# A change to a kernel

A Trainium2 kernel in raw Bass. Each change is traced through the code before it is run; then its result is given, and at the end why.

## The inputs

The reference program's inputs, by name, type and shape:

~~~text
L0_attn_x: float32 [8, 1024, 128]
L0_attn_W: float32 [128, 384]
L0_attn_b: float32 [384]
L0_ffn_wqkv: float32 [2, 128, 1536]
L0_ffn_q_scale: float32 [2, 64]
L0_ffn_k_scale: float32 [2, 64]
L0_ffn_wo: float32 [2, 512, 128]
L0_ffn_ln_g: float32 [2, 128]
L0_ffn_ln_b: float32 [2, 128]
L0_ffn_w1: float32 [2, 128, 682]
L0_ffn_b1: float32 [2, 682]
L0_ffn_w2: float32 [2, 341, 128]
L0_ffn_b2: float32 [2, 128]
~~~

## The kernel

This version passes the check below. Parts that the changes do not touch are left out, as marked.

~~~python
import concourse.bass as bass
from concourse import mybir
from contextlib import ExitStack
P = 128
BATCH = 8
SEQ = 1024
DIM = 128
TPB = SEQ // P
TILES = BATCH * TPB
DEPTH = 2
HEADS = 8
DH = 64
INNER = HEADS * DH
WINDOW = 64
HALF = DH // 2
# ... lines 16 to 21 left out
BANK = 512
# ... lines 23 to 25 left out
ATT_SCALE = float(DIM) ** -0.5
# ... lines 27 to 33 left out
def build_program(nc, x, W, b, wqkv, q_scale, k_scale, wo, ln_g, ln_b, w1, b1, w2, b2, xpos, out):
# ... lines 35 to 37 left out
    mm, tr = nc.tensor.matmul, nc.tensor.transpose
    with ExitStack() as ctx:
# ... lines 40 to 45 left out
        ident = sb("ident", [P, P])
# ... lines 47 to 91 left out
        w_qkv = sb("w_qkv", [P, 3 * INNER])
        w_o = sb("w_o", [P, INNER // P, DIM])
        base = sb("base", [P, TPB, 4, DH])
        tab = sb("tab", [P, TPB, 4, DH])
        qks = sb("qks", [P, 4, DH])
        w_qkv_hi = sb("w_qkv_hi", [P, 3 * INNER], f32r)
        w_qkv_lo = sb("w_qkv_lo", [P, 3 * INNER], f32r)
        hT_hi = sb("hT_hi", [P, 2, P], f32r)
        hT_lo = sb("hT_lo", [P, 2, P], f32r)
        h_in = part(2, DIM)
        sq = part(2 * INNER)
        terms = part(2, 2, INNER)
        rsum = part(2 * INNER)
        k_rot = part(INNER)
        wqT = part(2, HEADS // 2, P)
        wkT = part(HEADS // 2, 2 * P)
        part(BANK)
        wv = part(4, INNER)
        wvs = part(2, INNER)
        wprob = part(2, 4, P)
        wpT = part(2, 4, P)
        oT = part(HEADS // 2, P)
        ss = sb("ss", [P, 2, 2 * HEADS])
        rk = sb("rk", [P, HEADS])
        rq = sb("rq", [P, 2, HEADS])
        wnegmax = sb("wnegmax", [P, HEADS])
        wbias = sb("wbias", [P, HEADS])
        wrowsum = sb("wrowsum", [P, 2, HEADS])
        used[0] = 2 * DIM
        hc = part(2, GT, DIM)
        hid_tail = part(2, GT * P)
        hcT = part(GT * P)
        w_1 = sb("w_1", [P, 2 * HID])
        w_2 = sb("w_2", [P, NB, DIM])
        w_1_hi = sb("w_1_hi", [P, 2 * HID], f32r)
        w_1_lo = sb("w_1_lo", [P, 2 * HID], f32r)
        hcT_hi = sb("hcT_hi", [P, GT * P], f32r)
        hcT_lo = sb("hcT_lo", [P, GT * P], f32r)
        b_1 = sb("b_1", [P, 2, NB])
        ln_cols = sb("ln_cols", [P, 2])
        used[0] = 6 * SEQ
        gel = part(NB, GT * P)
        hid = part(2 * (NB - 1), GT * P)
        fst = sb("fst", [P, GT, 6])
        fmv = sb("fmv", [P, GT, 2])
        frs = sb("frs", [P, GT])
        used[0] = 0
        res = part(BATCH, SEQ)
        st2 = part(BATCH, TPB, 6)
        mv2 = part(BATCH, TPB, 2)
        rstd2 = part(BATCH, TPB)
        nmr2 = part(BATCH, TPB)
# ... lines 144 to 152 stand in the diff
        S = {n: sem(n) for n in names}
        def h_loaded(l, t, u):
            return S[f"h_ld{u}"], 4 * DMA * (l * (TILES // 2) + (t >> 1) + 1)
        def hi_shifted(l, t, u):
            return S[f"vs_hi{u}"], DMA * (l * (TILES // 2) + (t >> 1) + 1)
        def lo_shifted(l, t, u):
            return S[f"vs_lo{u}"], DMA * (l * (TILES // 2 - u) + (t >> 1) + 1)
        def group_loaded(l, g, u):
            return S[f"hc_ld{u}"], 4 * DMA * (l * (GROUPS // 2) + (g >> 1) + 1)
        def hidden(gu, m):
            return hid_tail[:, gu] if m == NB - 1 else hid[:, gu * (NB - 1) + m]
        def bounded(v, low, high):
            return v.with_bounds(min_val=low, max_val=high)
        def yslot(t):
            if isinstance(t, int):
                return t + t // TPB + 1
            return bounded(t + (t >> 3) + 1, 1, BATCH * (TPB + 1) - 1)
        block = ctx.enter_context(nc.Block())
        x_t = x.rearrange("b (i p) c -> b p i c", p=P)
        out_t = out.rearrange("b (i p) c -> b p i c", p=P)
        @block.sync
        def _(sp):
            sp.dma_start(w_in[:], W).then_inc(S["w_in_ld"], DMA)
            sp.dma_start(b_col[:], b[0:2 * DIM].rearrange("(s c) -> c s", s=2),
                         allow_slow_non_contiguous=True).then_inc(S["w_in_ld"], DMA)
            sp.dma_start(bv_all[:], b[2 * DIM:3 * DIM].partition_broadcast(P)).then_inc(S["w_in_ld"], DMA)
            def load(done, pairs):
                for dst, src in pairs:
                    sp.dma_start(dst, src, allow_slow_non_contiguous=True).then_inc(S[done], DMA)
            def load_attention_weights(l):
                at = bass.ds(l, 1)
                loads = [(w_qkv[:], wqkv[at].rearrange("a c n -> (a c) n")),
                         (w_o[:], wo[at].rearrange("a (k c) n -> (a c) k n", c=P))]
                for s, scale in enumerate((q_scale, k_scale)):
                    loads.append((qks[:, s, :], scale[at].rearrange("a c -> (a c)").partition_broadcast(P)))
                    loads.append((qks[:, 2 + s, :], scale[at].rearrange("a c -> (a c)").partition_broadcast(P)))
# ... lines 189 to 210 left out
            for s in (2, 3):
                for h in (0, HALF):
                    sp.dma_start(base[:, :, s, h:h + HALF], xpos[:, :, s, HALF - h:DH - h]).then_inc(S["consts"], DMA)
            def shifted(l, t, u, free=None):
                s = yslot(t)
                if free is not None:
                    sp.wait_ge(S["xt_ps"], free)
# ... lines 218 to 221 left out
            def v_shift(l, t, k, last=False):
                G, u = l * TILES + t, k % 2
                sp.wait_ge(S["v_ok"], G + 1)
# ... lines 225 to 236 left out
            for l in range(0, DEPTH):
# ... lines 238 to 250 left out
                sp.wait_ge(S["ss_ok"], (l + 1) * TILES)
# ... lines 252 to 267 left out
        def _(pool):
            pool.memset(ident[:], 0.0).then_inc(S["iota0"], 1)
# ... lines 270 to 277 left out
            pool.affine_select(out=ident[:], in_=ident[:], compare_op=ALU.not_equal, fill=1.0, base=0,
# ... lines 279 to 297 left out
            pool.sem_inc(S["zeroed"], 1)
            def rsqrt(dst, src, wait, done, n):
                pool.wait_ge(S[wait[0]], wait[1])
                pool.tensor_tensor(dst, src, eps[:, 0:n], ALU.add).then_inc(S["pool_step"], 1)
                pool.wait_ge(S["pool_step"], pstep(1))
                pool.tensor_tensor(dst, dst, half_neg[:, 0:n], ALU.pow).then_inc(S[done], 1)
            POOL_A = 2 + 3 * SLOTS
            def pstep(k):
                return pcount[0] + k
            pcount = [0]
            pool.wait_ge(S["zeroed"], 5)
            for n in range(2):
                pcount[0] = n
                rsqrt(rstd[:], mv[:, :, 1], ("n_mv", n + 1), "n_rstd", TPB)
            def slot_norms(s, u, applied):
                r, m, step = rstd3[:, u, :], nmean3[:, u, :], 2 + 3 * s
                if applied is not None:
                    pool.wait_ge(S["a_oap"], applied)
                pool.wait_ge(S["ln_mv"], s + 1)
                pool.tensor_tensor(r, mv3[:, u, :, 1], eps[:, 0:3], ALU.add).then_inc(S["pool_step"], 1)
                pool.tensor_tensor(m, mv3[:, u, :, 0], neg_one[:, 0:3], ALU.mult).then_inc(S["pool_step"], 1)
                pool.wait_ge(S["pool_step"], step + 2)
                pool.tensor_tensor(r, r, half_neg[:, 0:3], ALU.pow).then_inc(S["pool_step"], 1)
                pool.wait_ge(S["pool_step"], step + 3)
                pool.tensor_tensor(m, m, r, ALU.mult).then_inc(S["ln_rs"], 1)
            for s in range(4):
                slot_norms(s, s % 2, s - 2 if s > 2 else None)
            for p in range(2, SLOTS // 2 - 1):
                for u in range(2):
                    slot_norms(2 * p + u, u, 2 * p + u - 2)
            for s in (SLOTS - 2, SLOTS - 1):
                slot_norms(s, s % 2, min(s - 2, TILES))
            for l in range(0, DEPTH):
                def rotated(s):
                    halves = lambda a: a.rearrange("p (h two d) -> p h two d", two=2, d=HALF)
# ... lines 333 to 354 stand in the diff
                    pool.tensor_tensor(rq[:, u, :], ss[:, u, 0:HEADS], half_neg[:, 0:HEADS], ALU.pow).then_inc(S["rq_ok"], 1)
                for t in range(TILES):
                    norms(t)
                for g in range(0, GROUPS):
                    pcount[0] = POOL_A + l * GROUPS + g
                    rsqrt(frs[:], fmv[:, :, 1], ("c_mv", l * GROUPS + g + 1), "c_rs", GT)
            for n in range(BATCH + 2):
                if n < BATCH:
                    k = POOL_A + DEPTH * GROUPS + 3 * n
                    r, m = rstd2[:, n], nmr2[:, n]
                    pool.wait_ge(S["d_mv"], n + 1)
                    pool.tensor_tensor(r, mv2[:, n, :, 1], eps[:], ALU.add).then_inc(S["pool_step"], 1)
                    pool.tensor_tensor(m, mv2[:, n, :, 0], neg_one[:], ALU.mult).then_inc(S["pool_step"], 1)
                    pool.wait_ge(S["pool_step"], k + 2)
                    pool.tensor_tensor(r, r, half_neg[:, 0:TPB], ALU.pow).then_inc(S["pool_step"], 1)
                    pool.wait_ge(S["pool_step"], k + 3)
                    pool.tensor_tensor(m, m, r, ALU.mult).then_inc(S["d_rs"], 1)
                if n >= 2:
                    m, c = n - 2, slice(LAST_DVE, SEQ)
                    pool.wait_ge(S["d_app"], m + 1)
                    pool.tensor_tensor(res[:, m, c], res[:, m, c],
                                       xs[:, m * TPB:(m + 1) * TPB, :].rearrange("p i c -> p (i c)")[:, c],
                                       ALU.add).then_inc(S["d_pool"], 1)
        @block.scalar
        def _(act):
            A = act.activation
            act.wait_ge(S["zeroed"], 5)
            A(warm[:], eps[:, 0:1], ACT.Exp)
            act.wait_ge(S["a_bcol"], 1)
            def piece_out(q, u, j, ps):
                act.wait_ge(S["ch_ps"], 8 * q + j + 1)
                c = slice((j % 2) * BANK, (j % 2 + 1) * BANK)
                if j < 2:
                    done = A(xT[:, c], bank(ps), ACT.Copy)
                elif j < 4:
                    done = A(qT[:, u, c], bank(ps), ACT.Identity, bias=b_col[:, 0:1], scale=ATT_SCALE)
                else:
                    done = A(kT[:, u, c], bank(ps), ACT.Identity, bias=b_col[:, 1:2])
                done.then_inc(S["ch_a"], 1)
            def first_exps(g, i):
                n, u = (i + 1) * P, i % 2
                act.wait_ge(S["a_nm"], g + 1)
                A(prob[:, u, 0:n], PS[:, u * 2 * BANK:u * 2 * BANK + n], ACT.Exp,
                  bias=negmax[:, u:u + 1], accum_out=rowsum[:, u:u + 1]).then_inc(S["a_exp"], 1)
            def o_apply(t, i, slot):
                u = (i + 1) % 2
                act.wait_ge(S["ln_rs"], slot)
                A(o_sb[:, i % TPB, :], o_sb[:, i % TPB, :], ACT.Identity, bias=nmean3[:, u, O:O + 1],
                  scale=rstd3[:, u, O:O + 1]).then_inc(S["a_oap"], 1)
            def first_attention(bt, u, first=False, last=False):
                for i in range(TPB):
                    g = bt * TPB + i
                    act.wait_ge(S["a_pt"], g + 1)
                    n = min((i + 1) * P, BANK)
                    A(pT[:, 0:n], bank(4, n), ACT.Copy).then_inc(S["a_pt_a"], 1)
                    if not last and i < 6:
                        piece_out(bt + 1, 1 - u, i, 7)
                    if not (last and i == TPB - 1):
                        first_exps(g + 1, (i + 1) % TPB)
                    if not (first and i < 2):
                        o_apply(g - 2, (i - 2) % TPB, g)
                    act.wait_ge(S["a_rinv"], g + 1)
                    act.wait_ge(S["a_pv"], g + 1)
                    A(o_sb[:, i, :], bank(6, DIM), ACT.Copy, scale=rinv[:, i % 2:i % 2 + 1]).then_inc(S["a_o"], 1)
            for j in range(6):
                piece_out(0, 0, j, j)
            first_exps(0, 0)
            first_attention(0, 0, first=True)
            first_attention(1, 1)
            for p in range(1, BATCH // 2 - 1):
                first_attention(2 * p, 0)
                first_attention(2 * p + 1, 1)
            first_attention(BATCH - 2, 0)
            first_attention(BATCH - 1, 1, last=True)
            for t in (TILES - 2, TILES - 1):
                o_apply(t, t % TPB, t + 2)
            for l in range(0, DEPTH):
                def h_evac(t):
                    act.wait_ge(S["xt_ps"], l * TILES + t + 1)
# ... lines 434 to 443 stand in the diff
                    if not (isinstance(t, int) and t < 4):
                        act.wait_ge(S["o_ps"], G - 3)
                        act.wait_ge(*hi_shifted(l, t - 4, k % 2))
                        act.wait_ge(*lo_shifted(l, t - 4, k % 2))
                    A(wv[:, k, :], bank(2), ACT.Copy).then_inc(S["v_ok"], 1)
                def exps(t, r):
                    G, u = l * TILES + t, t % 2
                    act.wait_ge(S["nm_ok"], G + 1)
                    for g in range(HEADS // 2):
                        h = 2 * g + r
                        last = A(wprob[:, r, g, :], bank(3 + r, P, g * P), ACT.Exp, bias=wbias[:, h:h + 1], scale=rq[:, u, h:h + 1],
                                 accum_out=wrowsum[:, u, 4 * r + g:4 * r + g + 1])
                    last.then_inc(S["probs"], 1)
                def q_evac(t):
                    act.wait_ge(S["q_turned"], l * TILES + t + 1)
                    A(wqT[:, t % 2], bank(5).rearrange("p (g c) -> p g c", c=P), ACT.Copy).then_inc(S["q_t"], 1)
                def k_evac(t):
                    u = t % 2
                    act.wait_ge(S["k_turned"], l * TILES + t + 1)
# ... lines 463 to 497 stand in the diff
                    act.wait_ge(S["c_hT"], l * GROUPS + g + 1)
                    A(hcT_hi[:], hcT, ACT.Copy).then_inc(S["c_hi"], 1)
                def gelus(g, blocks):
                    for m in blocks:
                        o, n = HBLK[m]
                        act.wait_ge(S["c_g_ps"], NB * (l * GROUPS + g) + m + 1)
                        A(gel[0:n, m, :], bank(5 + m)[0:n], ACT.Gelu, bias=b_1[0:n, 1, m:m + 1]).then_inc(S["c_gel"], 1)
                act.wait_ge(S["wf_ld"], DMA * WF_LOADS * (l + 1))
                hT_evac(0)
                ot_evac(TILES - 1)
                gelus(0, range(NB))
                for g in range(1, GROUPS):
                    hT_evac(g)
                    gelus(g, range(NB))
            act.wait_ge(S["stream"], 2 * DEPTH + 1)
            for n in range(BATCH):
                act.wait_ge(S["d_rs"], n + 1)
                for i in range(TPB):
                    last = A(res[:, n, i * DIM:(i + 1) * DIM], ys[:, n * (TPB + 1) + 1 + i, :], ACT.Identity,
                             bias=nmr2[:, n, i:i + 1], scale=rstd2[:, n, i:i + 1])
                last.then_inc(S["d_app"], 1)
        @block.vector
        def _(dve):
            V = nc.vector
            def wait_then_go(semaphore, value, k=0):
                dve.wait_ge(semaphore, value)
                V.memset(carrier[:, k:k + 1], 0.0)
            def stats(dst_mv, dst_st, tiles, n, base_count, s="c_step"):
                for i in range(n):
                    last = V.bn_stats(dst_st[:, i, :], tiles(i))
                last.then_inc(S[s], 1)
                wait_then_go(S[s], base_count + 1)
                for i in range(n):
                    last = V.bn_aggr(dst_mv[:, i, :], dst_st[:, i, :])
                return last
# ... lines 533 to 536 left out
            V.tensor_copy(identb[:], ident[:]).then_inc(S["zeroed"], 1)
# ... lines 538 to 558 left out
            def attention_weights_high(n):
                dve.wait_ge(S["wa_ld"], DMA * WA_LOADS * (n + 1))
                V.tensor_copy(w_qkv_hi[:], w_qkv[:]).then_inc(S["wa_hi"], 1)
            def rotation_tables():
                V.tensor_tensor(tab[:], base[:], qks[:].unsqueeze(1).broadcast_to([P, TPB, 4, DH]),
                                ALU.mult).then_inc(S["tab_ok"], 1)
            def attention_weights_low(n):
                dve.wait_ge(S["wa_hi"], n + 1)
                V.tensor_tensor(w_qkv_lo[:], w_qkv[:], w_qkv_hi[:].bitcast(f32), ALU.subtract).then_inc(S["wa_lo"], 1)
# ... lines 568 to 644 left out
            dve.sem_inc(S["h_go"], 1)
            T, B1 = TILES, BATCH - 1
            slot_stats(0, (T - 1, TPB - 1), None, (T - 4, B1, TPB - 4))
            V.memset(wkT[:, :, 2 * P - WINDOW:], 0.0).then_inc(S["dve_step"], 1)
            V.memset(wvs[WINDOW:P, 0, :], 0.0).then_inc(S["dve_step"], 1)
            for k in (3, 2):
                x1_sum(B1, TPB - k, T - k)
            dve.wait_ge(S["ln_rs"], T)
            slot_apply(yt_(B1, TPB - 5), xt_(B1, TPB - 5), 1, Y).then_inc(S["a_y"], 1)
            slot_aggr(T, 0, (O, Y), T + 1)
            dve.wait_ge(S["dve_step"], 2)
            dve.sem_inc(S["stream"], 1)
            dve.wait_ge(S["consts"], 5 * DMA)
            rotation_tables()
            x1_sum(B1, TPB - 1, T - 1)
            dve.wait_ge(S["ln_rs"], T + 1)
            slot_apply(yt_(B1, TPB - 4), xt_(B1, TPB - 4), 0, Y).then_inc(S["a_y"], 1)
            wait_then_go(S["x1_step"], T, 1)
            for k, at in ((3, Y), (2, N), (1, O)):
                last = V.bn_stats(st3[:, 1, at, :], xt_(B1, TPB - k))
            last.then_inc(S["ln_step"], 1)
            slot_aggr(T + 1, 1, (O, N, Y), T + 2)
            attention_weights_low(0)
            dve.wait_ge(S["ln_rs"], T + 2)
            for k, at in ((3, Y), (2, N), (1, O)):
                slot_apply(yt_(B1, TPB - k), xt_(B1, TPB - k), 1, at).then_inc(S["a_y"], 1)
            dve.wait_ge(S["a_y"], TILES)
            for l in range(0, DEPTH):
                dve.wait_ge(S["tab_ok"], l + 1)
                def ff_weights():
                    dve.wait_ge(S["wf_ld"], DMA * WF_LOADS * (l + 1))
                    V.tensor_copy(w_1_hi[:], w_1[:]).then_inc(S["wf_hi"], 1)
                    dve.wait_ge(S["wf_hi"], l + 1)
                    V.tensor_tensor(w_1_lo[:], w_1[:], w_1_hi[:].bitcast(f32), ALU.subtract).then_inc(S["wf_lo"], 1)
                def h_low(t):
                    dve.wait_ge(S["h_hi"], l * TILES + t + 1)
# ... lines 681 to 693 stand in the diff
                                    bank(s).rearrange("p (h d) -> p h d", d=DH).unsqueeze(1).broadcast_to([P, 2, HEADS, DH]),
                                    tab[:, i, s::2, :].unsqueeze(2).broadcast_to([P, 2, HEADS, DH]),
                                    ALU.mult).then_inc(S["k_rot" if s else "q_rot"], 1)
                def rowmax(t):
                    G = l * TILES + t
                    dve.wait_ge(S["sc_ps"], G + 1)
                    V.tensor_reduce(wnegmax[:].rearrange("p (g r) -> p r g", r=2),
                                    PS[:, 3 * BANK:5 * BANK].rearrange("p (r g c) -> p r g c", r=2, c=P),
                                    AX.X, ALU.max, negate=True).then_inc(S["mx_ok"], 1)
                def exp_bias(t):
                    G = l * TILES + t
                    dve.wait_ge(S["mx_ok"], G + 1)
                    dve.wait_ge(S["rq_ok"], G + 1)
                    V.tensor_tensor(wbias[:], wnegmax[:], rq[:, t % 2, :], ALU.mult).then_inc(S["nm_ok"], 1)
                def probs_norm(t, r):
                    G, c, u = l * TILES + t, slice(4 * r, 4 * r + 4), t % 2
                    dve.wait_ge(S["probs"], 2 * G + r + 1)
                    wrinv = bank(3 + r, 4)
                    V.reciprocal(wrinv, wrowsum[:, u, c]).then_inc(S["rinv_ok"], 1)
                    dve.wait_ge(S["rinv_ok"], 2 * G + r + 1)
                    V.tensor_tensor(wprob[:, r], wprob[:, r], wrinv.unsqueeze(2).broadcast_to([P, 4, P]), ALU.mult).then_inc(S["pn_ok"], 1)
                def residual(t):
                    G = l * TILES + t
                    dve.wait_ge(S["wo_ps"], G + 1)
# ... lines 718 to 724 stand in the diff
                        rowmax(t)
# ... lines 726 to 739 stand in the diff
                        ff_weights()
                def group_stats(g, gu):
                    wait_then_go(*group_loaded(l, g, gu))
                    stats(fmv, fst, lambda i: hc[:, gu, i, :], GT, l * GROUPS + g).then_inc(S["c_mv"], 1)
                def group_norm(g, gu):
                    dve.wait_ge(S["c_rs"], l * GROUPS + g + 1)
                    for i in range(GT):
                        last = V.tensor_scalar(hc[:, gu, i, :], hc[:, gu, i, :], fmv[:, i, 0:1], frs[:, i:i + 1],
                                               ALU.subtract, ALU.mult)
                    last.then_inc(S["c_hn"], 1)
                def group_low(g):
                    dve.wait_ge(S["c_hi"], l * GROUPS + g + 1)
                    V.tensor_tensor(hcT_lo[:], hcT, hcT_hi[:].bitcast(f32), ALU.subtract).then_inc(S["c_lo"], 1)
                group_stats(0, 0)
                slot(TILES - 1)
                residual(TILES - 2)
                group_norm(0, 0)
                V.memset(hid_tail[64:P], 1.0).then_inc(S["ones"], 1)
                group_low(0)
                residual(TILES - 1)
                dve.wait_ge(S["updated"], (l + 1) * TILES)
                dve.wait_ge(S["ones"], l + 1)
                dve.sem_inc(S["stream"], 1)
                def gate(g, gu, m):
                    o, n = HBLK[m]
                    dve.wait_ge(S["c_gel"], NB * (l * GROUPS + g) + m + 1)
                    V.scalar_tensor_tensor(out=hidden(gu, m)[0:n], in0=bank(2 + m)[0:n], scalar=b_1[0:n, 0, m:m + 1],
                                           in1=gel[0:n, m, :], op0=ALU.add, op1=ALU.mult).then_inc(S["c_hid"], 1)
                def group_residual(g, gu, end=False):
                    G = l * GROUPS + g
                    dve.wait_ge(S["c_out_ps"], G + 1)
                    if not end:
                        dve.wait_ge(*group_loaded(l, g + 1, 1 - gu))
                    s = (g >> 1) * (TPB + 1) + 1 + gu * GT
                    if not isinstance(g, int):
                        s = bounded(s, 1, BATCH * (TPB + 1) - GT)
# ... lines 776 to 826 left out
        def _(pe):
            def three_passes(o, a_hi, a_lo, b_hi, b_lo):
                mm(o, a_hi, b_hi, start=True, stop=False)
                mm(o, a_hi, b_lo, start=False, stop=False)
                return mm(o, a_lo, b_hi, start=False, stop=True)
            pe.wait_ge(S["zeroed"], 5)
            pe.wait_ge(S["w_in_ld"], 3 * DMA)
            def piece(q, u, j, ps, alone=False):
                h = j % 2
                if j < 2:
# ... lines 837 to 839 left out
                    for i in range(4):
                        done = tr(bank(ps, P, i * P), xn[:, 4 * j + i, :], ident[:])
                elif j < 6:
# ... lines 843 to 845 left out
                    done = mm(bank(ps), w_in[:, s * DIM:(s + 1) * DIM], xT[:, h * BANK:(h + 1) * BANK],
                              start=True, stop=True)
                else:
                    if not alone:
                        pe.wait_ge(*((S["ch_v"], 2 * q + 1) if h else (S["ch_a"], 6 * q + 6)))
                    for i in range(4):
                        done = mm(bank(ps, DIM, i * DIM), xT[:, (4 * h + i) * P:(4 * h + i + 1) * P],
                                  w_in[:, 2 * DIM:3 * DIM], start=True, stop=True)
                done.then_inc(S["ch_ps"], 1)
# ... lines 855 to 863 left out
            def first_attention(bt, u, first=False, last=False):
                for i in range(TPB):
# ... lines 866 to 868 left out
                    elif not last:
                        pe.wait_ge(S["ch_a"], 6 * (bt + 1) + 6)
                        first_scores(g + 1, 0, 1 - u)
                    pe.wait_ge(S["a_exp"], g + 1)
                    for j in range(i + 1):
                        done = tr(bank(4 + j // 4, P, (j % 4) * P), prob[:, i % 2, j * P:(j + 1) * P], ident[:])
                    done.then_inc(S["a_pt"], 1)
                    if not last:
                        piece(bt + 1, 1 - u, i, 7)
                    if i == 0:
                        pe.wait_ge(S["ch_v"], 2 * bt + 2)
                    pe.wait_ge(S["a_pt_a"], g + 1)
                    if i >= 4:
                        pe.wait_ge(S["a_pt_v"], bt * 4 + i - 3)
                    if not (first and i == 0):
                        pe.wait_ge(S["a_o"], g)
                    for j in range(i + 1):
                        done = mm(bank(6, DIM), pT[:, j * P:(j + 1) * P], v_sb[:, u, j * DIM:(j + 1) * DIM],
                                  start=(j == 0), stop=(j == i))
                    done.then_inc(S["a_pv"], 1)
            for j in range(8):
                piece(0, 0, j, j, alone=True)
            pe.wait_ge(S["ch_a"], 6)
            first_scores(0, 0, 0, early=True)
            first_attention(0, 0, first=True)
            first_attention(1, 1)
            for p in range(1, BATCH // 2 - 1):
                first_attention(2 * p, 0)
                first_attention(2 * p + 1, 1)
            first_attention(BATCH - 2, 0)
            first_attention(BATCH - 1, 1, last=True)
            for l in range(0, DEPTH):
                pe.wait_ge(S["wa_lo"], l + 1)
                def xt(t):
                    G, u = l * TILES + t, t % 2
                    pe.wait_ge(*h_loaded(l, t, u))
# ... lines 905 to 923 stand in the diff
                def turn_k(t):
                    G = l * TILES + t
                    pe.wait_ge(S["k_ok"], G + 1)
                    if t + 1 < TILES:
                        pe.wait_ge(S["h_t"], G + 2)
                    for c in range(INNER // P):
# ... lines 930 to 938 stand in the diff
                    pe.wait_ge(S["pt_ok"], 2 * G + 2)
                    pe.wait_ge(*hi_shifted(l, t, u))
                    if t:
                        pe.wait_ge(*lo_shifted(l, t - 1, 1 - u))
                        pe.wait_ge(S["updated"], G)
                    for g in range(HEADS // 2):
                        for win in range(2):
                            for r in range(2):
                                h, rows = 2 * g + r, slice(r * DH, (r + 1) * DH)
                                q = slice(win * WINDOW, (win + 1) * WINDOW)
                                keys = wv[:, k, h * DH:(h + 1) * DH] if win else wvs[:, u, h * DH:(h + 1) * DH]
                                last = mm(bank(7, P, g * P)[rows, q], keys, wpT[:, r, g, q], start=True, stop=True)
                    last.then_inc(S["o_ps"], 1)
                def wscores(t):
                    G, u = l * TILES + t, t % 2
# ... lines 954 to 960 stand in the diff
                        kind = 0 if win or u else 2 if t % TPB == 0 else 1
                        mm(bank(3 + r)[q], identb[rows, rows], band[rows, kind, :], start=True, stop=False)
                    for g in range(HEADS // 2):
                        for win, r, q, rows in tiles:
                            if win:
                                keys = wkT[rows, g, u * P:(u + 1) * P]
                            elif u:
                                keys = wkT[rows, g, WINDOW:WINDOW + P]
                            else:
                                keys = wkT[rows, g, :].rearrange("p (s c) -> p s c", c=WINDOW)[:, 0:4:3, :]
                            last = mm(bank(3 + r, P, g * P)[q], wqT[rows, u, g, q], keys, start=False, stop=(g == HEADS // 2 - 1))
                    last.then_inc(S["sc_ps"], 1)
                def project(t):
                    pe.wait_ge(S["ot_ok"], l * TILES + t + 1)
                    for c in range(INNER // P):
                        last = mm(bank(7, DIM), oT[:, c, :], w_o[:, c, :], start=(c == 0), stop=(c == INNER // P - 1))
# ... lines 977 to 996 stand in the diff
                        turn_k(t + 1)
                    if t >= 1:
# ... lines 999 to 1005 stand in the diff
                    G = l * GROUPS + g
                    pe.wait_ge(S["c_hn"], G + 1)
                    if not first:
                        pe.wait_ge(S["c_hid"], NB * (G - 1) + 1)
                    for i in range(GT):
# ... lines 1011 to 1016 stand in the diff
                turn_h(0, 0, first=True)
                project(TILES - 1)
                pe.wait_ge(S["stream"], 2 * l + 2)
                pe.wait_ge(S["wf_lo"], l + 1)
                def up(g, gu, first=False):
                    G = l * GROUPS + g
                    pe.wait_ge(S["c_lo"], G + 1)
                    for m, (o, n) in enumerate(HBLK):
                        if not first:
                            pe.wait_ge(S["c_hid"], NB * (G - 1) + m + 1)
                        for b0, c0 in ((2, o), (5, HID + o)):
                            last = three_passes(bank(b0 + m)[0:n], w_1_hi[:, c0:c0 + n], w_1_lo[:, c0:c0 + n],
                                                hcT_hi[:], hcT_lo[:])
                        last.then_inc(S["c_g_ps"], 1)
                def down(g, gu):
                    G = l * GROUPS + g
                    pe.wait_ge(S["c_hid"], NB * (G + 1))
                    pe.wait_ge(S["c_out_free"], G + 1)
                    for i in range(GT):
                        for m, (o, n) in enumerate(HBLK):
                            n += m == NB - 1
                            last = mm(bank(gu, DIM, i * DIM), hidden(gu, m)[0:n, i * P:(i + 1) * P], w_2[0:n, m, :],
                                      start=(m == 0), stop=(m == NB - 1))
                    last.then_inc(S["c_out_ps"], 1)
                def gslot(g, gu, first=False, last=False):
                    up(g, gu, first)
                    if not last:
                        turn_h(g + 1, 1 - gu)
                    if not first:
                        down(g - 1, 1 - gu)
                gslot(0, 0, first=True)
                for p in range(0, GROUPS // 2 - 1):
                    gslot(2 * p + 1, 1)
                    gslot(2 * p + 2, 0)
                gslot(GROUPS - 1, 1, last=True)
# ... lines 1052 to 1054 left out
def xpos_tables():
    import numpy as np
    f = np.float32
    half_idx = np.arange(0, DH, 2, dtype=f)
    inv_freq = (f(1.0) / np.power(f(10000.0), half_idx / f(DH))).astype(f)
    t = np.arange(SEQ, dtype=f)
    freqs = t[:, None] * inv_freq[None, :]
    base = (half_idx + f(0.4 * DH)) / f(1.4 * DH)
# ... lines 1063 to 1069 left out
    return np.ascontiguousarray(tab.reshape(TPB, P, 4, DH).transpose(1, 0, 2, 3))
# ... lines 1071 to 1087 left out
~~~

## The check

Each version is built for the chip and then run in the instruction-level simulator with its race detector on. The run must end, and the outputs must be finite and agree with the reference within bounds. A version can fail by a data race, a semaphore race, a deadlock, NaN or inf, wrong values, a read of memory that it has not written, or a refusal by the build. The simulator fills memory that was never written with NaN and refuses most reads of bytes that still belong to an earlier tile.

## Change 1, to the kernel above

~~~diff
--- before.py
+++ after.py
@@ -144,9 +144,10 @@
         PS = ctx.enter_context(nc.psum_tensor("PS", [P, 8 * BANK], f32))
         def bank(n, cols=BANK, off=0):
             return PS[:, n * BANK + off:n * BANK + off + cols]
+        turned = (5, 2)
         names = """consts iota0 h_go w_in_ld wa_ld wf_ld x_ld zeroed n_step n_mv n_rstd ln_step ln_mv ln_rs x1_step a_xn ch_ps
             ch_a ch_v a_sc a_nm a_exp a_pt a_pt_a a_pt_v a_pv a_o a_oap a_bcol dve_step pool_step stream h_ld0
-            h_ld1 xt_ps h_hi h_t wa_hi wa_lo wf_hi wf_lo tab_ok q_ps k_ps v_ps sq_ok ss_sum ss_ok rk_ok rq_ok
+            h_ld1 xt_ps h_hi h_t wa_hi wa_lo wf_hi wf_lo tab_ok q_ps k_ps v_ps q_sq k_sq ss_sum ss_ok rk_ok rq_ok
             q_rot k_rot q_sum k_sum k_ok q_t k_t sc_ps mx_ok nm_ok probs pt_ps pt_ok rinv_ok pn_ok v_ok vs_hi0 vs_hi1 vs_lo0
             vs_lo1 o_ps ot_ok wo_ps q_turned k_turned hc_ld0 hc_ld1 c_step c_mv c_rs c_hn c_t_ps c_hT c_hi c_lo
             c_g_ps c_gel c_hid c_out_ps c_out_free d_mv d_rs d_app d_nrm d_pool stored a_y a_rinv updated ones""".split()
@@ -333,22 +334,22 @@
                     return pool.tensor_tensor(halves(rsum[:, s * INNER:(s + 1) * INNER]), halves(terms[:, s, 0, :]),
                                               halves(terms[:, s, 1, :])[:, :, ::-1, :], ALU.add)
                 def norms(t):
-                    G, u, c = l * TILES + t, t % 2, INNER
+                    G, u = l * TILES + t, t % 2
                     pool.wait_ge(S["q_rot"], G + 1)
                     if G:
                         pool.wait_ge(S["q_turned"], G)
                     rotated(0).then_inc(S["q_sum"], 1)
-                    pool.wait_ge(S["ss_ok"], G + 1)
+                    pool.wait_ge(S["k_rot"], G + 1)
                     if G:
                         pool.wait_ge(S["k_ok"], G)
+                    rotated(1).then_inc(S["k_sum"], 1)
+                    pool.wait_ge(S["ss_ok"], G + 1)
                     pool.tensor_tensor(rk[:], ss[:, u, HEADS:], half_neg[:, 0:HEADS], ALU.pow).then_inc(S["rk_ok"], 1)
-                    pool.wait_ge(S["k_rot"], G + 1)
-                    rotated(1).then_inc(S["k_sum"], 1)
                     pool.wait_ge(S["rk_ok"], G + 1)
                     pool.wait_ge(S["k_sum"], G + 1)
                     if G:
                         pool.wait_ge(S["k_turned"], G)
-                    pool.tensor_tensor(k_rot.rearrange("p (h d) -> p h d", d=DH), rsum[:, c:].rearrange("p (h d) -> p h d", d=DH),
+                    pool.tensor_tensor(k_rot.rearrange("p (h d) -> p h d", d=DH), rsum[:, INNER:].rearrange("p (h d) -> p h d", d=DH),
                                        rk[:].unsqueeze(2).broadcast_to([P, HEADS, DH]), ALU.mult).then_inc(S["k_ok"], 1)
                     if G >= 2:
                         pool.wait_ge(S["probs"], 2 * (G - 1))
@@ -434,10 +435,10 @@
                     A(hT_hi[:, t % 2, :], bank(6, P), ACT.Copy).then_inc(S["h_hi"], 1)
                 def square(t, s):
                     G = l * TILES + t
-                    if G and not s:
+                    if G:
                         act.wait_ge(S["ss_ok"], G)
                     act.wait_ge(S["k_ps" if s else "q_ps"], G + 1)
-                    A(sq[:, s * INNER:(s + 1) * INNER], bank(s), ACT.Square).then_inc(S["sq_ok"], 1)
+                    A(sq[:, s * INNER:(s + 1) * INNER], bank(s), ACT.Square).then_inc(S["k_sq" if s else "q_sq"], 1)
                 def v_evac(t, k):
                     G = l * TILES + t
                     act.wait_ge(S["v_ps"], G + 1)
@@ -463,35 +464,35 @@
                     A(wkT[:, :, u * P:(u + 1) * P], bank(6).rearrange("p (g c) -> p g c", c=P), ACT.Copy).then_inc(S["k_t"], 1)
                 def pt_evac(t, r):
                     act.wait_ge(S["pt_ps"], 2 * (l * TILES + t) + r + 1)
-                    A(wpT[:, r].rearrange("p g c -> p (g c)"), bank(3 + r), ACT.Copy).then_inc(S["pt_ok"], 1)
+                    A(wpT[:, r].rearrange("p g c -> p (g c)"), bank(turned[r]), ACT.Copy).then_inc(S["pt_ok"], 1)
                 def ot_evac(t):
                     act.wait_ge(S["o_ps"], l * TILES + t + 1)
                     A(oT, bank(7), ACT.Copy).then_inc(S["ot_ok"], 1)
                 def slot(t):
-                    new, nxt, cur = t + 2 < TILES, 0 <= t + 1 < TILES, t >= 0
-                    if new:
-                        h_evac(t + 2)
-                    if nxt:
+                    if t >= 1:
+                        pt_evac(t - 1, 0)
+                        pt_evac(t - 1, 1)
+                    if 0 <= t + 2 < TILES:
+                        square(t + 2, 0)
+                    if t >= 0:
+                        exps(t, 0)
+                    if 0 <= t + 2 < TILES:
+                        square(t + 2, 1)
+                    if t >= 0:
+                        exps(t, 1)
+                    if 0 <= t + 1 < TILES:
                         q_evac(t + 1)
-                    if t >= 2:
-                        ot_evac(t - 2)
-                    if cur:
-                        v_evac(t, t % 4)
-                    if new:
-                        square(t + 2, 0)
-                    if cur:
-                        exps(t, 0)
-                        exps(t, 1)
-                    if new:
-                        square(t + 2, 1)
-                    if nxt:
                         k_evac(t + 1)
-                    if cur:
-                        pt_evac(t, 0)
-                        pt_evac(t, 1)
-                for t in range(-2, TILES):
+                    if t + 3 < TILES:
+                        h_evac(t + 3)
+                    if 0 <= t + 1 < TILES:
+                        v_evac(t + 1, (t + 1) % 4)
+                    if t >= 1:
+                        ot_evac(t - 1)
+                for t in range(-3, TILES):
                     slot(t)
-                ot_evac(TILES - 2)
+                pt_evac(TILES - 1, 0)
+                pt_evac(TILES - 1, 1)
                 def hT_evac(g):
                     act.wait_ge(S["c_t_ps"], l * GROUPS + g + 1)
                     A(hcT, bank(2), ACT.Identity, bias=ln_cols[:, 1:2], scale=ln_cols[:, 0:1]).then_inc(S["c_hT"], 1)
@@ -681,13 +682,14 @@
                     V.tensor_tensor(hT_lo[:, t % 2, :], bank(6, P), hT_hi[:, t % 2, :].bitcast(f32), ALU.subtract).then_inc(S["h_t"], 1)
                 def sumsq(t):
                     G = l * TILES + t
-                    dve.wait_ge(S["sq_ok"], 2 * G + 2)
+                    dve.wait_ge(S["q_sq"], G + 1)
+                    dve.wait_ge(S["k_sq"], G + 1)
                     V.tensor_reduce(ss[:, t % 2, :], sq.rearrange("p (h d) -> p h d", d=DH), AX.X, ALU.add).then_inc(S["ss_sum"], 1)
                     dve.wait_ge(S["ss_sum"], G + 1)
                     V.tensor_scalar(ss[:, t % 2, :], ss[:, t % 2, :], NORM_MIN2, None, ALU.max).then_inc(S["ss_ok"], 1)
                 def rotate(t, s):
                     G, i = l * TILES + t, t % TPB
-                    dve.wait_ge(S["sq_ok"], 2 * G + s + 1)
+                    dve.wait_ge(S["k_sq" if s else "q_sq"], G + 1)
                     if G:
                         dve.wait_ge(S["k_sum" if s else "q_sum"], G)
                     V.tensor_tensor(terms[:, s].rearrange("p a (h d) -> p a h d", d=DH),
@@ -718,7 +720,7 @@
                     yt = ys[:, bass.ds(yslot(t), 1), :].rearrange("p a c -> p (a c)")
                     V.tensor_tensor(yt, yt, bank(7, DIM), ALU.add).then_inc(S["updated"], 1)
                 def slot(t):
-                    new, nxt, cur = t + 2 < TILES, 0 <= t + 1 < TILES, t >= 0
+                    new, cur = t + 2 < TILES, t >= 0
                     if new:
                         h_low(t + 2)
                     if cur:
@@ -726,14 +728,16 @@
                         exp_bias(t)
                     if new:
                         rotate(t + 2, 0)
+                    if cur:
+                        probs_norm(t, 0)
                     if t >= 2:
                         residual(t - 2)
+                    if new:
+                        rotate(t + 2, 1)
                     if cur:
-                        probs_norm(t, 0)
                         probs_norm(t, 1)
                     if new:
                         sumsq(t + 2)
-                        rotate(t + 2, 1)
                 for t in range(-2, TILES - 1):
                     slot(t)
                     if t == 0:
@@ -905,19 +909,23 @@
                     if G >= 2:
                         pe.wait_ge(S["k_t"], G - 1)
                     tr(bank(6, P), h_in[:, u, :], ident[:]).then_inc(S["xt_ps"], 1)
-                def qkv(t, n, done, freed):
+                def qkv(t, n):
                     G, u = l * TILES + t, t % 2
-                    if n == 0:
+                    if n < 2:
                         pe.wait_ge(S["h_t"], G + 1)
-                    if G:
-                        pe.wait_ge(S[freed], G)
+                        if G:
+                            pe.wait_ge(S["k_rot" if n else "q_rot"], G)
+                    elif t >= 2:
+                        pe.wait_ge(S["pt_ok"], 2 * (G - 1))
+                    elif t:
+                        pe.wait_ge(S["v_ok"], G)
                     c = slice(n * INNER, (n + 1) * INNER)
-                    three_passes(bank(n), hT_hi[:, u, :], hT_lo[:, u, :], w_qkv_hi[:, c], w_qkv_lo[:, c]).then_inc(S[done], 1)
+                    three_passes(bank(n), hT_hi[:, u, :], hT_lo[:, u, :], w_qkv_hi[:, c], w_qkv_lo[:, c]).then_inc(S[("q_ps", "k_ps", "v_ps")[n]], 1)
                 def turn_q(t):
                     G = l * TILES + t
                     pe.wait_ge(S["q_sum"], G + 1)
-                    if G:
-                        pe.wait_ge(S["q_t"], G)
+                    if G >= 2:
+                        pe.wait_ge(S["pt_ok"], 2 * (G - 2) + 1)
                     for c in range(INNER // P):
                         last = tr(bank(5, P, c * P), rsum[:, c * P:(c + 1) * P], ident[:])
                     last.then_inc(S["q_turned"], 1)
@@ -930,9 +938,14 @@
                         last = tr(bank(6, P, c * P), k_rot[:, c * P:(c + 1) * P], ident[:])
                     last.then_inc(S["k_turned"], 1)
                 def turn_probs(t, r):
-                    pe.wait_ge(S["pn_ok"], 2 * (l * TILES + t) + r + 1)
+                    G = l * TILES + t
+                    pe.wait_ge(S["pn_ok"], 2 * G + r + 1)
+                    if t + 1 < TILES:
+                        pe.wait_ge(S["v_ok" if r else "q_t"], G + 2)
+                    elif r:
+                        pe.wait_ge(S["v_ok"], G + 1)
                     for g in range(HEADS // 2):
-                        last = tr(bank(3 + r, P, g * P), wprob[:, r, g, :], ident[:])
+                        last = tr(bank(turned[r], P, g * P), wprob[:, r, g, :], ident[:])
                     last.then_inc(S["pt_ps"], 1)
                 def values(t):
                     G, u, k = l * TILES + t, t % 2, t % 4
@@ -954,7 +967,7 @@
                     pe.wait_ge(S["q_t"], G + 1)
                     pe.wait_ge(S["k_t"], G + 1)
                     if G:
-                        pe.wait_ge(S["pt_ok"], 2 * G)
+                        pe.wait_ge(S["pn_ok"], 2 * G)
                     tiles = [(win, r, slice(win * WINDOW, (win + 1) * WINDOW), slice(r * DH, (r + 1) * DH))
                              for win in range(2) for r in range(2)]
                     for win, r, q, rows in tiles:
@@ -977,20 +990,20 @@
                     last.then_inc(S["wo_ps"], 1)
                 def slot(t):
                     new, nxt, cur = t + 2 < TILES, 0 <= t + 1 < TILES, t >= 0
-                    if nxt:
-                        turn_q(t + 1)
                     if new:
                         xt(t + 2)
                         if t == -2:
                             pe.wait_ge(S["stream"], 2 * l + 1)
                     if cur:
                         wscores(t)
+                    if t >= 1:
+                        turn_probs(t - 1, 1)
                     if new:
-                        qkv(t + 2, 0, "q_ps", "q_rot")
+                        qkv(t + 2, 0)
+                        qkv(t + 2, 1)
                     if nxt:
-                        qkv(t + 1, 2, "v_ps", "v_ok")
-                    if new:
-                        qkv(t + 2, 1, "k_ps", "k_rot")
+                        turn_q(t + 1)
+                        qkv(t + 1, 2)
                     if t >= 2:
                         project(t - 2)
                     if nxt:
@@ -999,7 +1012,6 @@
                         values(t - 1)
                     if cur:
                         turn_probs(t, 0)
-                        turn_probs(t, 1)
                 for t in range(-2, TILES - 1):
                     slot(t)
                 def turn_h(g, gu, first=False):
@@ -1011,6 +1023,7 @@
                         last = tr(bank(2, P, i * P), hc[:, gu, i, :], ident[:])
                     last.then_inc(S["c_t_ps"], 1)
                 slot(TILES - 1)
+                turn_probs(TILES - 1, 1)
                 project(TILES - 2)
                 values(TILES - 1)
                 pe.wait_ge(S["v_ok"], (l + 1) * TILES)
~~~

### Trace

1. Hunks in order.
 - Names: adds `turned = (5, 2)`; `sq_ok` becomes `q_sq` and `k_sq`.
 - Pool `norms`: `rotated(1)` moves ahead of the `ss_ok` wait and `rk`.
 - ACT `square`: waits `ss_ok` for both halves and increments the split names.
 - ACT `pt_evac` reads banks 5 and 2. ACT `slot` is reordered, runs from -3, evacuates h at t+3, v at t+1, probabilities of t-1, o of t-1, and gains a tail.
 - DVE: `sumsq` and `rotate` wait on the split names; the slot order changes.
 - PE `qkv` has new waits on bank 2; `turn_q` waits `pt_ok`; `turn_probs` writes banks 5 and 2 and waits `q_t` or `v_ok`; `wscores` waits `pn_ok`. The PE slot is reordered, with `turn_probs(t-1, 1)` one slot later and a tail call.

2. Does bank 5 keep its data? The PE order is `turn_q(t+1)` in slot t, then `turn_probs(t,0)` at its end, then `turn_q(t+2)` in slot t+1. `turn_probs(t,0)` waits `q_t >= G+2`, the evacuation of tile t+1. `turn_q(T)` waits `pt_ok >= 2(G-2)+1`, which is `pt_evac(T-2,0)`. First trips: `turn_q(0)` has no wait; `turn_q(1)` in slot 0 follows `wscores(0)`, which waited `q_t >= 1`. Last trip: `turn_probs(TILES-1,0)` has no extra wait, but `wscores(TILES-1)` waited `q_t >= TILES`. In layer 1, tile 1, the same `wscores(0)` wait serves. Bank 5 is ordered.

3. Bank 2: `qkv(T,2)` runs in slot T-1, after `turn_probs(T-2,1)`. It waits `pt_ok >= 2(T-1)`, both evacuations of T-2. `turn_probs(T-2,1)` itself waits `v_ok >= T`, so v of T-1 has been read. T=1 waits `v_ok >= 1`, with no probabilities in between. The tail `turn_probs(TILES-1,1)` waits `v_ok >= G+1`. Then `turn_h` writes bank 2 after `values(TILES-1)`, which waited `pt_ok >= 2G+2`. Only ACT reads the bank, so no DVE access collides.

4. Banks 3 and 4: DVE still writes `wrinv = bank(3 + r, 4)` and reads it back. `wscores(t+1)` now waits `pn_ok >= 2G`, which is both `probs_norm` calls of tile t; those waited `probs`, so the exponentials have read the scores. DVE on bank 3 beside `exps(t,1)` on bank 4 is two banks.

5. Suspicion: `turn_probs(t,1)` now follows `wscores(t+1)`, so `sc_ps` no longer protects `wprob[:,1]` from `exps(t+1,1)`. ACT slot t+1, however, starts with `pt_evac(t,1)`, which waits `pt_ps >= 2G+2`; the exponentials come behind it. For `wpT`, `pt_evac(t,0)` waits for `turn_probs(t,0)`, issued behind `values(t-1)`. The Trainium skill's TensorE page says matmuls complete in program order, so the old `wpT` has been read.

6. Banks 0 and 1: `qkv(T,n)` waits `q_rot` or `k_rot >= G`. Each rotate waited its own `q_sq` or `k_sq`, so both readers are done. `sq`: each square waits `ss_ok >= G`, and `sumsq` waits both names. `terms`: `rotate` waits `q_sum` or `k_sum`.

7. Bank 6 and `hT_hi`: `h_evac(t+3)` writes parity (t+1)%2. It waits for `xt(t+3)` in PE slot t+1, issued after `qkv(t+1,2)` of slot t, so the operand is free. `xt(t+3)` waits `k_t >= t+2`, the evacuation of k tile t+1. `turn_k(t+1)` waits `h_t` for tile t+2. `xt(1)` in slot -1 has no `k_t` wait in layer 0, but `qkv(0,0)` already waited `h_t >= 1`.

8. Pool: `rotated(1)` waits `k_rot` and `k_ok >= G`, so `rsum` and `rk` of the previous tile are consumed. `rk` is written after that wait. `ss[:, t%2]` is rewritten by `sumsq(t+2)`, after `exp_bias(t)` waited `rq_ok`, which Pool raises after waiting `rk_ok`. `INNER` replaces `c` with the same value.

9. Deadlock, first trips. ACT -3: `h_evac(0)` needs `xt(0)`. PE -2: `qkv(0,0)` needs `h_t` 1, from DVE -2. ACT -2: squares of 0, then `h_evac(1)` on `xt(1)` in PE -1. ACT -1: squares of 1, q and k of 0, `h_evac(2)` on `xt(2)` in PE 0 (needs `k_t` 1, already given), `v_evac(0)`. PE 0: `wscores(0)`, `qkv(2,0)`, `qkv(2,1)`, `turn_q(1)`, `qkv(1,2)` on `v_ok` 1. All are reachable.

10. Middle slot t. PE `turn_probs(t-1,1)` needs `v_ok >= t+1`; ACT gives it in slot t-1 behind `h_evac(t+2)`, whose `xt(t+2)` is first in PE slot t. ACT then does `pt_evac(t-1)`, and `square(t+2,0)` on `q_ps`, which PE reaches with `h_t` from the first DVE item. `exps(t,0)` needs `nm_ok`, from DVE ahead of the rotates. `residual(t-2)` needs `project(t-2)`, behind `turn_q(t+1)` (`q_sum` from `norms(t+1)`, whose `q_rot`, `k_rot` and `ss_ok` stem from DVE slot t-1) and behind `qkv(t+1,2)` (`pt_ok >= 2t`, already given). `turn_probs(t,0)` closes on `probs_norm(t,0)` and `q_evac(t+1)`. `ot_evac(t-1)` needs `values(t-1)`, which needs `updated >= t-1` from that residual. No cycle.

11. Tail: `ot_evac(TILES-2)` is in ACT's last slot and needs `values(TILES-2)` from PE slot TILES-1. `pt_evac(TILES-1,*)` follows, PE has issued both turns, then `project(TILES-2)` finds `ot_ok >= TILES-1`. DVE's `residual(TILES-2)` lets `values(TILES-1)` go. Counts: `pt_ok` and `pt_ps` gain 2 per tile, `v_ok`, `h_hi` and `ot_ok` 1, so layer 1 indices agree.

12. `oT` and bank 7: `ot_evac(t-1)` follows `values(t-1)`, which is behind `project(t-2)` on PE and behind `updated`. Both are free.

13. `wvs`: the old `v_evac(t)` stood behind `ot_evac(t-2)`, so `v_ok` implied `values(t-2)` done. Now `h_evac(t+2)` gives the same through `xt(t+2)`, except for the last two tiles, where no `h_evac` runs. There the shift DMA into `wvs` relies on what SP itself has waited for. Lines 225 to 236, the body of `v_shift`, are left out, so this stays open. `v_evac` itself carries explicit `o_ps`, `hi_shifted` and `lo_shifted` waits.

14. Overlay: `hc` lies on `sq`; SP waits `ss_ok >= (l+1)*TILES`. `hcT` and `hid_tail` lie on `terms`; they are written after `c_rs` or `c_hn`, which follow Pool's last `norms`. `sq_ok` has no remaining printed use.

15. Weighing: no printed line shows a fault. The riskiest new access is `exps(t+1,1)` overwriting `wprob[:,1]`, closed by `pt_evac(t,1)` waiting `pt_ps` ahead of it on ACT. The remaining doubt is a data race on `wvs` at the last two tiles if `v_shift` lacks its own `o_ps` wait. The forecast is a pass.

Verdict before the run: it passes the check (chance of passing: 81 in 100).

### Result

The version passed the check. It also gave the right result on a Trainium2 chip.

## Why change 1 passed

A near version failed with a data race:

~~~text
PsumBankConflict: PSUM bank conflict (core 0): PE WRITE(PS) and the earlier Activation READ(PS) both use PSUM bank 2, partitions 0-31, and nothing orders them: the earlier instruction is Activation instruction #315 and engine PE is only synchronized with Activation instructions through #314.
Prior Instruction I-4722 : ACT Activation wait:S[v_ps]>=1 out=[dt.float32@region_set+7424:[[13824, 128], [1, 512]]] in=[dt.float32@PS_set+1024:[[4096, 128], [1, 512]], 0, 1, 0] func=ActivationFunctionType.Copy  update:S[v_ok]++1
[cut]
~~~

From that version to this one:

~~~diff
--- before.py
+++ after.py
@@ -916,6 +916,8 @@
                         if G:
                             pe.wait_ge(S["k_rot" if n else "q_rot"], G)
-                    elif G >= 2:
+                    elif t >= 2:
                         pe.wait_ge(S["pt_ok"], 2 * (G - 1))
+                    elif t:
+                        pe.wait_ge(S["v_ok"], G)
                     c = slice(n * INNER, (n + 1) * INNER)
                     three_passes(bank(n), hT_hi[:, u, :], hT_lo[:, u, :], w_qkv_hi[:, c], w_qkv_lo[:, c]).then_inc(S[("q_ps", "k_ps", "v_ps")[n]], 1)
~~~

The place most easily broken is the reuse of bank 2, now written by both `qkv(t, 2)` and `turn_probs(t, 1)`. From t = 2, `qkv` waits `pt_ok >= 2 * (G - 1)`. That wait also covers the older value read: `turn_probs(t-2, 1)` waited `v_ok >= G + 2` in its own G, so the v of tile t-1 was already copied out.

Tile 1 has no earlier `turn_probs` between its `qkv` and that of tile 0, because `turn_probs(0, 1)` comes one PE slot later. There `elif t: pe.wait_ge(S["v_ok"], G)` orders the matmul behind `v_evac(0)`.

The near version had `elif G >= 2` and no second branch, so at G = 1 `qkv(1, 2)` waited for nothing on bank 2. Its message names exactly that read: an Activation with `wait:S[v_ps]>=1`, input `PS_set+1024` (2 * 512, bank 2), and PE synchronised only through #314, one short of #315.

In layer 1 the near wait at t = 1 would be `pt_ok >= 2 * TILES`, already met by layer 0, so it would not order `v_evac(0)` either (not run).

The deciding rule is that the reader and the next writer of one bank and 32-partition quadrant, on two engines, must be ordered. It comes from the message and the PSUM skill page.

The trace in hindsight. Step 3 decided it: "T=1 waits `v_ok >= 1`, with no probabilities in between" is the very line whose absence broke the near version.

False in step 3: "Only ACT reads the bank". `gate` on DVE reads `bank(2 + m)`, which is bank 2 at m = 0; the claim holds only inside the attention loop. False in step 2: "`turn_q(0)` has no wait". It waits `q_sum >= G + 1`, and in layer 1 also `pt_ok`.

The layer 1 entry, `qkv(0, 2)` without a `v_ok` or `pt_ok` wait, was not traced; part of the `stream` chain is left out. Step 13 rested on the omitted body of `v_shift`; the pass settles that doubt for the check.

To carry over. When a PSUM bank gains a second use in a pipelined loop, check that each writer's wait covers the last reader on the first tiles of every layer, where the other use has not yet occurred and a running count may already be met.
